# A change to a kernel

A Trainium2 kernel in raw Bass. Each change is traced through the code before it is run; then its result is given, and at the end why.

## The inputs

From the reference program:

~~~python
kernel_name = 'mk_cond_seq_d2_seqx_r2_331cf4'
~~~

The reference program's inputs, by name, type and shape:

~~~text
x: float32 [4, 1024, 512]
cond_1024: float32 [4, 512]
L0_cond_ln_g: float32 [512]
L0_cond_ln_b: float32 [512]
L0_cond_Wg: float32 [512, 512]
L0_cond_bg: float32 [512]
L0_cond_Wb: float32 [512, 512]
L0_cond_bb: float32 [512]
L0_cond_Wqkv: float32 [1536, 512]
L0_cond_bqkv: float32 [1536]
L0_cond_Wp: float32 [512, 512]
L0_cond_bp: float32 [512]
L0_cond_W1: float32 [2048, 512]
L0_cond_b1: float32 [2048]
L0_cond_W2: float32 [512, 2048]
L0_cond_b2: float32 [512]
L1_cond_g1: float32 [512]
L1_cond_w_ada1: float32 [1024, 512]
L1_cond_b_ada1: float32 [1024]
L1_cond_w_qkv: float32 [1536, 512]
L1_cond_b_qkv: float32 [1536]
L1_cond_w_proj: float32 [512, 512]
L1_cond_b_proj: float32 [512]
L1_cond_g2: float32 [512]
L1_cond_w_ada2: float32 [1024, 512]
L1_cond_b_ada2: float32 [1024]
L1_cond_w_fc1: float32 [2048, 512]
L1_cond_b_fc1: float32 [2048]
L1_cond_w_fc2: float32 [512, 2048]
L1_cond_b_fc2: float32 [512]
~~~

## The kernel

This version passes the check below. Parts that the changes do not touch are left out, as marked.

~~~python
from contextlib import ExitStack
from itertools import islice
import concourse.bass as bass
from concourse import mybir
FP32, BF16, F32R = mybir.dt.float32, mybir.dt.bfloat16, mybir.dt.float32r
ALU = mybir.AluOpType
ACT = mybir.ActivationFunctionType
AX = mybir.AxisListType
P = 128
B, T, D = 4, 1024, 512
H, HD = 16, 32
FF = 2048
TT = T // P
KC = D // P
FC = FF // P
HALF = 512
NJ = 4
NQ = H // NJ
STEPS = 8
CHUNKS = 16
# ... lines 21 to 27 left out
TERNARY = [("ada1", KC, 2 * D), ("ada2", KC, 2 * D), ("qkv", KC, 3 * D), ("proj", KC, D),
# ... lines 29 to 32 left out
PIECES = [[(W_AT[name], a, c, *SHAPES[name]) for name in names for _, k, n in [TERNARY[W_AT[name]]]
# ... lines 34 to 38 left out
class Chain:
    def __init__(self, eng, sem, start=0, total=None):
        self.eng, self.sem, self.start, self.total, self.n = eng, sem, start, total, 0
    def mark(self, ins):
        self.n += 1
        return ins.then_inc(self.sem, 1)
# ... lines 45 to 67 left out
    for _ in range(n):
        pe.matmul(bank[:, 0:P], ident, ident, start=True, stop=True)
# ... lines 70 to 82 stand in the diff
    ST_CREDIT = NJ * CHUNKS
    EXP_CREDIT = 4
# ... lines 85 to 100 left out
    SET = NJ + 1 + 1 + 2 * (3 + 1)
# ... lines 102 to 104 left out
    PRELUDE = CHUNKS - 2
    def __init__(self, nc, ctx, sems, name, scale, out_scale, ident, stage, staged, values, tok, ps, prior=None, apart=False):
        sb = lambda n, s, d: ctx.enter_context(nc.sbuf_tensor(name + n, s, d))
        sem = lambda n: sems.new(name + n)
# ... lines 109 to 111 left out
        self.st_ring, self.mx_ring = ring(CHUNKS + 14), ring(2 * CHUNKS + 10)
# ... lines 113 to 124 left out
        self.s_load = [sem(f"load{j}") for j in range(NJ)]
        self.s_m = [sem(f"m{j}") for j in range(NJ)]
        self.s_st = sem("st")
# ... lines 128 to 140 left out
        self.s_otr = sem("otr")
        self.s_rec = sem("rec_ok")
# ... lines 143 to 149 stand in the diff
        self.sum_at = -(-nc.sbuf_base // 32) * 32
        self.sum = sb("sum", [P, self.NS, HALF], FP32)
        self.ones = sb("unit", [P, HD], FP32)
        self.ots = sb("ots", [P, 2, HALF], FP32)
        self.mxs = sb("mxs", [P, 2, CHUNKS], FP32)
# ... lines 155 to 159 left out
        self.one = sb("one", [P, 1], FP32)
    def setup_pool(self, pool):
# ... lines 162 to 165 left out
        for j in range(NJ):
# ... lines 167 to 177 left out
    def credits_pe(self, pe):
        pe.sem_inc(self.s_st, self.ST_CREDIT)
# ... lines 180 to 199 left out
        for dst, at, src in ((self.q, 0, self.qh), (self.q, 1, self.qh), (self.q, 2, self.ql),
                             (self.k, 0, self.kh), (self.k, 1, self.kl), (self.k, 2, self.kh)):
# ... lines 202 to 207 left out
    def first_loads(self, sp, b, some=range(3)):
        for j in some:
            self.load(sp, b, H * b + j, 0, j)
    def run_sp(self, sp, b, late, after, extra=None, ready=None):
# ... lines 212 to 291 left out
        at = CHUNKS * k + c
# ... lines 293 to 302 left out
        at = CHUNKS * k + n
# ... lines 304 to 308 left out
    def values_round(self, pe, E, r):
# ... lines 310 to 319 left out
        for c, (half, kt) in enumerate(self.VALUES[r]):
# ... lines 321 to 324 left out
            mm = pe.matmul(self.ot[half % 2][HD * c:HD * (c + 1), :], weights, tile, start=r == rounds[0], stop=r == rounds[-1])
        mm.then_inc(self.s_pv, 1)
    def out_transpose(self, pe, U, u):
        pe.wait_ge(self.s_ots, U + 1 + 1)
        for t in range(4):
            for c in range(P // HD):
                mm = pe.matmul(self.ot[u][HD * c:HD * (c + 1), t * (HD + 1):(t + 1) * (HD + 1)],
# ... lines 332 to 336 left out
    def run_pe(self, pe, b, extra=None):
# ... lines 338 to 389 left out
    def run_act(self, act, b, extra=None, upper=None, lower=None):
        def head(i, k, N, ok, steps):
            for s in range(steps):
                if k == 0 and s == 4 and upper:
                    upper()
                if s == 3 and ok(k - 1):
                    for u in (1,) if k % 2 else (0, 1):
                        self.out_copy(act, 2 * N - 2 + u, self.pair(b, i, k - 1), (k - 1) % 2, u)
                if s == 7 and ok(k) and k % 2 == 0:
                    self.out_copy(act, 2 * N, self.pair(b, i, k), 0, 0)
                if ok(k):
                    for r in range(2):
                        if k == 0 and s < 4 and lower:
                            lower(2 * s + r)
                        self.exp(act, k, N, self.pair(b, i, k - 1), s, r)
                if s == 4 and ok(k + 1):
                    self.m_row(act, N + 1, (k + 1) % NJ, 1)
                if extra:
                    extra(k, s)
        self.loop(b, head)
# ... lines 410 to 436 left out
    def run_dve(self, dve, b, spare, extra=None):
# ... lines 438 to 457 left out
def layer0(nc, ins, mod, x_in, x_out, ss1, ident, ps):
    ctx, sems = ExitStack(), Semaphores(nc)
    with ctx:
        sb = lambda n, s, d: ctx.enter_context(nc.sbuf_tensor("a_" + n, s, d))
        sem = lambda n: sems.new("a_" + n)
        def shared(name, shape, other, wanted):
            at = -(-nc.sbuf_base // 32) * 32
            return sb(name, shape, FP32), nc.alloc_sbuf_tensor_at("a_" + other, wanted, F32R, offset=at)
        keep = Pending.shared = ExitStack()
        def kept(name, shape, other, wanted):
            at = -(-nc.sbuf_base // 32) * 32
            return keep.enter_context(nc.sbuf_tensor(name, shape, FP32)), nc.alloc_sbuf_tensor_at("a_" + other, wanted, F32R, offset=at)
        Pending.xv, h_lo = kept("xv", [P, TT, D], "h_lo", [P, TT, KC, P])
        Pending.tok, h_hi = kept("tok", [P, TT, D], "h_hi", [P, KC, T])
        xv, tok, h_lo, h_hi = Pending.xv[:, :, :], Pending.tok[:, :, :], h_lo[:, :, :, :], h_hi[:, :, :]
        Pending.stage_at = nc.sbuf_base
        stage = Pending.stage = [keep.enter_context(nc.sbuf_tensor(n, [P, KC, T], F32R)) for n in ("qh", "ql", "kh", "kl")]
        s_hi, s_lo = sem("hi"), sem("lo")
        att = Pending.att = Attention(nc, keep, sems, "a_", 1.0, float(D) ** -0.5, ident, stage, (s_hi, s_lo), xv, tok, ps)
        am1 = Pending.am1 = keep.enter_context(nc.sbuf_tensor("am1", [P, 5, TT], FP32))
        Pending.own_at = -(-nc.sbuf_base // 32) * 32
        w, w_lo = shared("w", [P, KC, 3 * D], "w_lo", [P, KC, 3 * D])
        next_w = Pending.w = nc.alloc_sbuf_tensor_at("a_next_w", [P, KC, 3 * D], BF16, offset=Pending.own_at)
        next_wp = Pending.wp = nc.alloc_sbuf_tensor_at("a_next_wp", [P, KC, D], BF16, offset=Pending.own_at + 6 * KC * D)
# ... lines 482 to 495 left out
        part = sb("part", [P, len(PIECES), max(len(g) for g in PIECES)], FP32)
# ... lines 497 to 505 stand in the diff
        c4 = late[1][0:B, 0:D]
        vrow = late[1][0:ROWS, D:D + P]
        gb_rows = late[1][0:B, 2 * D:4 * D].rearrange("b (i d) -> b i d", i=2)
# ... lines 509 to 515 left out
        s_w, s_late = sem("w_in"), sem("late_in")
        s_x, s_res = sem("x_in"), sem("res_in")
# ... lines 518 to 523 left out
        s_ghi, s_glo, s_ones = sem("w_hi"), sem("w_lo"), sem("ones")
        s_gin, s_gout = [sem(f"w_hi_in{g}") for g in range(5)], [sem(f"w_hi_out{g}") for g in range(5)]
# ... lines 526 to 531 stand in the diff
        s_w0 = sem("w_in_first")
        s_small, s_wg, s_wb, s_unit, s_cd, s_cb, s_vt_ps = (sem(n) for n in ("small", "wg_in", "wb_in", "unit_ok", "cd", "cb", "vec_t"))
        s_gb, s_mod0, s_mt0, s_rows0, s_pro = (sem(n) for n in ("gb", "mod0", "mod0_t", "rows0", "v_pro"))
        s_mout, s_wl, s_wsum, s_tot, s_inv, s_wr = (sem(n) for n in ("mout", "wl", "wsum", "tot", "inv_ok", "wr"))
        s_vw, s_clip, s_tern, s_wout = (sem(n) for n in ("v_weights", "clip", "tern", "wout"))
        s_emb, s_ve, s_mode, s_mte, s_rowse = (sem(n) for n in ("emb", "v_emb", "mod_e", "mod_e_t", "rows_e"))
        s_g1_in, s_sd2, s_v1, s_n1, s_n2 = (sem(n) for n in ("g1_in", "sd2", "v_next", "n1", "n2"))
# ... lines 539 to 543 left out
        Y_BANK = (3, 4, 5, 0, 1, 2, 6, 7)
        tail_home = lambda b, t: ps[:, Y_BANK[t], :] if t < 6 or b == B - 1 else xs[:, t, :]
        FRONT_BANK = lambda b: Y_BANK if b else tuple(range(UN))
        EXACT = lambda b: (7,) if b else (4, 5, 6, 7)
        exacts = lambda b, n: 4 * min(b, 1) + max(b - 1, 0) + sum(i < n for i in EXACT(b))
        TOKENS = [(k, c) for c in range(2) for k in range(KC - 1)] + [(KC - 1, 0), (KC - 1, 1)]
# ... lines 550 to 556 stand in the diff
        pflat = att.p[:, :, :].rearrange("p a n -> p (a n)")
        junk = att.ots[:, :, :].rearrange("p u n -> p (u n)").bitcast(BF16)
        piece = lambda b, j: pflat[:, PIECE * j:PIECE * (j + 1)] if b == 0 else pflat[:, 2 * PIECE + j % 2 * PIECE:2 * PIECE + (j % 2 + 1) * PIECE]
        done = lambda b: sum(len(g) for g in PIECES[:b])
# ... lines 561 to 570 left out
        sums = nc.alloc_sbuf_tensor_at("a_w_hi", [P, 2 * T], F32R, offset=att.sum_at)
        HOMES = [att.q[3][:, :], att.k[3][:, :], sums[:, 0:T], sums[:, T:2 * T]]
# ... lines 573 to 605 left out
        with nc.Block() as block:
            @block.sync
            def _(sp):
# ... lines 609 to 619 left out
                def load_hi(g):
                    for i in range(2) if g == KC else (g,):
                        sp.wait_ge(s_gout[g], 32 if g == KC else 16)
                        sp.dma_start(HOMES[i].bitcast(FP32), Pending.w_hi[:, (KC if g == KC else 0) + i, :]).then_inc(s_gin[g], 16)
                def first(b):
                    for lo, landed in ((0, s_x0), (4, s_x)):
                        sp.dma_start(xn[:, lo:lo + 4, :], x_in[lo * P:(lo + 4) * P, :].rearrange("(t p) d -> p t d", p=P)).then_inc(landed, 16)
                    sp.dma_start(cT[:, :, :], ins["cT"].rearrange("(k p) b -> p k b", p=P)).then_inc(s_ct, 16)
                    for i, (n, landed) in enumerate((("wgT", s_wg), ("wbT", s_wb))):
                        sp.dma_start(wgb[:, i, :, :], ins[n].rearrange("(k p) n -> p k n", p=P)).then_inc(landed, 16)
                    sp.dma_start(c4, ins["c"]).then_inc(s_small, 16)
                    for name, n in VECTORS:
                        sp.dma_start(vrow[ROW[name]:ROW[name] + n, :], ins[name].rearrange("(k p) -> k p", p=P)).then_inc(s_small, 16)
                    wt = ins["wqkvT"].rearrange("(k p) n -> p k n", p=P)
                    for m in (0, KC):
                        sp.dma_start(w[:, :, m * P:(m + 1) * P], wt[:, :, m * P:(m + 1) * P]).then_inc(s_w0, 16)
                    sp.dma_start(bqk[:, :], ins["bqk"]).then_inc(s_w, 16)
                    for lo, hi in ((P, D), (D + P, 3 * D)):
                        sp.dma_start(w[:, :, lo:hi], wt[:, :, lo:hi]).then_inc(s_w, 16)
                    sp.dma_start(bv[:, :], rows(ins["bv"], P)).then_inc(s_w, 16)
# ... lines 640 to 642 left out
                def quantized(b):
                    if b < B - 1:
                        sp.wait_ge(s_wout, 16 * (2 + done(b + 1) - done(1) + 2))
                        weights(b + 1, (0, 1))
                    for t in range(TT) if b < B - 1 else ():
                        sp.wait_ge(s_q1, TT * b + t + 1)
                        sp.dma_start(Pending.xq[b, :, t, :], bits(b)[t]).then_inc(s_qout, 16)
                    sp.wait_ge(s_dq, b + 1)
                    sp.dma_start(Pending.dq_col[b, :, :], am1[:, 4, :]).then_inc(s_qout, 16)
                    sp.wait_ge(s_dqrow, b + 1)
                    sp.dma_start(Pending.dq_row[b, :].rearrange("(t p) -> t p", p=P), dq_t).then_inc(s_qout, 16)
                def batch(b, last):
# ... lines 655 to 667 stand in the diff
                            sp.dma_start(next_wp[:, :, :], wq["proj"]).then_inc(s_next, 16)
# ... lines 669 to 674 stand in the diff
                        load_hi(3)
                        sp.wait_ge(s_qk, 2 * UN * b + 8)
# ... lines 677 to 685 left out
                    att.load_m(sp, H * b, 0)
                    att.run_sp(sp, b, late, after, ready=ready)
# ... lines 688 to 693 stand in the diff
                        for g in range(3):
# ... lines 695 to 700 stand in the diff
                        sp.wait_ge(s_wsum, done(b + 1) + 2)
                        weights(b + 1, (2, 3))
                    for t in range(TT):
                        sp.wait_ge(s_x1, TT * b + t + 1 + 1)
                        sp.dma_start(x_out[bass.ds(b * T + t * P, P), :], xs[:, t, :]).then_inc(s_store, 16)
                    if last:
                        quantized(b)
                sp.sem_inc(s_store, 16)
                batches(sp, first, batch)
# ... lines 710 to 717 stand in the diff
                def shift(b):
                    pool.wait_ge(s_g1_in, 16 * (b + 1))
                    for t in range(TT):
                        pool.wait_ge(s_n1, TT * (b + 1))
# ... lines 722 to 727 stand in the diff
                        pool.wait_ge(s_tern, done(b) + n + 1)
                        pool.dma_start(wq[TERNARY[i][0]][:, a:a + k, c:c + cols],
                                       ternary(b, j).rearrange("p (k n) -> p k n", k=k)).then_inc(s_wout, 16)
                    if b == 0:
                        pool.wait_ge(s_rowse, 1)
                        for i in range(2):
                            pool.dma_start(mods[i + 1].rearrange("b i (k p) -> (b i k) p", p=P),
                                           mod_t[2 * B * KC * i:2 * B * KC * (i + 1), :]).then_inc(s_wout, 16)
# ... lines 736 to 739 left out
                    pool.wait_ge(s_vp, TT * (b + 1))
                    pool.memset(att.k[3][96:98, :].bitcast(FP32), 1.0).then_inc(s_ones, 1)
# ... lines 742 to 748 stand in the diff
                    if last:
                        pool.wait_ge(s_g1_in, 16 * (b + 1))
                    for t in range(TT + 4 if last else TT + 1):
                        if t < TT:
                            pool.wait_ge(s_zt, TT * b + t + 1)
                            pool.wait_ge(s_xb, TT * b + t + 1)
                            pool.tensor_tensor(h1[:, t, :], h1[:, t, :], mod_r[:, 1, :], ALU.add).then_inc(s_hb, 1)
                        if 1 <= t <= TT:
                            pool.wait_ge(s_gm, TT * b + t)
                            pool.wait_ge(s_hb, TT * b + t)
                            pool.tensor_tensor(xs[:, t - 1, :], xs[:, t - 1, :], h1[:, t - 1, :], ALU.add).then_inc(s_x1, 1)
                        if last and t >= 4:
# ... lines 761 to 766 stand in the diff
                def front(b, some):
                    for n in some:
# ... lines 769 to 783 left out
                        for i in range(4):
                            mm = pe.transpose(ps[:, FRONT_BANK(b)[n], i * P:(i + 1) * P], xn[:, 4 * c + i, k * P:(k + 1) * P], ident)
                        mm.then_inc(s_tr, 1)
                def tokens(b, i):
                    k, c = TOKENS[i]
                    if i == 0:
                        pe.wait_ge(att.s_mxr, CHUNKS * H * (b + 1) + att.MX_CREDIT)
                    if i < EARLY:
                        pe.wait_ge(att.s_o, 2 * H * b + 2 * NJ * (KC - 1) + 2)
# ... lines 793 to 816 stand in the diff
                    pe.wait_ge(s_dq, b + 1)
                    pe.transpose(dq_ps, am1[:, 4, :], ident).then_inc(s_dqt, 1)
                def first(b):
                    busy(pe, ident, ps[:, 6, :], 40)
                    pe.wait_ge(s_ct, 16)
                    for i, landed in enumerate((s_wg, s_wb)):
# ... lines 823 to 825 left out
                        for k in range(KC):
                            mm = pe.matmul(gb_row_ps[:, i, :], cT[:, k, :], wgb[:, i, k, :], start=k == 0, stop=k == KC - 1)
                        mm.then_inc(s_gb, 1)
                    pe.wait_ge(s_small, 16 * (1 + len(VECTORS)))
                    pe.transpose(vec_ps, vrow, ident[0:ROWS, 0:ROWS]).then_inc(s_vt_ps, 1)
                    for i in range(2):
                        pe.wait_ge(s_gbc, i + 1)
                        for c in range(KC):
                            mm = pe.transpose(gb_ps[:, i, c, :], gb_rows[:, i, c * P:(c + 1) * P], ident[0:B, 0:B])
                    mm.then_inc(s_gbt, 1)
# ... lines 836 to 838 left out
                def batch(b, last):
# ... lines 840 to 844 left out
                    for v in range(2 * UN + TT):
# ... lines 846 to 857 left out
                        for i, (hw, hh) in enumerate(((True, True), (False, True), (True, False))):
# ... lines 859 to 862 left out
                            for k in range(KC):
                                if v < 2 * UN:
                                    m, c = UNITS[v]
                                    lhs = group(g)[:, k, m // KC, :] if hw else w_lo[:, k, m * P:(m + 1) * P]
                                    rhs = h_hi[:, k, c * HALF:(c + 1) * HALF] if hh else h_lo[:, 4 * c:4 * c + 4, k, :]
# ... lines 868 to 871 left out
                                mm = pe.matmul(ps[:, bank(b, v), :], lhs, rhs, start=(i, k) == (0, 0), stop=(i, k) == (2, KC - 1))
                        mm.then_inc(s_qk if v < 2 * UN else s_vp, 1)
                        if 0 <= v - PRE < att.PRELUDE:
                            att.prelude_pe(pe, b, v - PRE)
                        if v == TOT_AT[b]:
                            for j, (i, _, _, _, _) in enumerate(PIECES[b]):
                                pe.wait_ge(s_wsum, done(b) + j + 1)
                                mm = pe.matmul(total(i), unit[:, :], part[:, b, j:j + 1], start=j == 0 or PIECES[b][j - 1][0] != i,
                                               stop=j + 1 == len(PIECES[b]) or PIECES[b][j + 1][0] != i)
                            mm.then_inc(s_tot, 1)
                        if b == 0 and v == EMB_AT:
                            pe.wait_ge(s_tern, len(PIECES[0]))
                            pe.wait_ge(s_inv, len(STREAMS[0]))
                            for i in range(2):
                                for c in range(2 * KC):
                                    for k in range(KC):
                                        mm = pe.matmul(emb_ps[:, i, c, :],
                                                       ternary(0, 2 * i + k // 2)[:, k % 2 * 2 * D + c * P:k % 2 * 2 * D + (c + 1) * P],
                                                       cqT[:, k, :], start=k == 0, stop=k == KC - 1)
                            mm.then_inc(s_emb, 1)
# ... lines 892 to 896 left out
                        if v == MT[b > 0]:
                            pe.wait_ge(s_rowse, 1)
                            if b:
# ... lines 900 to 905 stand in the diff
                        for t, c in PART_AT.get((k, s), ()):
                            projected(b, t, c)
                    att.run_pe(pe, b, extra)
                    tokens(b, EARLY)
                    projected(b, 2, 1)
                    tokens(b, EARLY + 1)
# ... lines 912 to 919 left out
                    else:
                        pe.wait_ge(s_n1, TT * (b + 1) - 1)
                        busy(pe, ident, ps[:, Y_BANK[0], :], 11)
                        token_scales(b)
                        busy(pe, ident, ps[:, Y_BANK[0], :], 10)
                batches(pe, first, batch)
            @block.scalar
            def _(act):
# ... lines 928 to 930 left out
                def modulate(b, some):
                    for n in some:
                        c, k = HALVES[n]
                        to, at = h_hi[:, k, c * HALF:(c + 1) * HALF], ps[:, FRONT_BANK(b)[n], :]
                        if n in EXACT(b):
                            act.wait_ge(s_trG, exacts(b, n) + 1)
                            act.activation(to, at, ACT.Copy).then_inc(s_trA, 1)
# ... lines 938 to 962 left out
                def first(b):
# ... lines 964 to 967 left out
                    for n in range(KC):
                        act.wait_ge(s_tr, n + 1)
                        act.activation(h_hi[:, n, 0:HALF], ps[:, FRONT_BANK(0)[n], :], ACT.Identity,
# ... lines 971 to 979 left out
                def batch(b, last):
                    def unit_work(v):
# ... lines 982 to 992 left out
                            act.activation(piece(b, j), piece(b, j), ACT.Identity, bias=MAGIC, scale=inv[:, i:i + 1]).then_inc(s_wr, 1)
                        if b and SCALE_AT <= v < SCALE_AT + TT // 2:
# ... lines 995 to 1000 stand in the diff
                            act.wait_ge(s_x1, TT * b + 1 - (TT - 2 if v == 1 else 0))
                        hi = stage[0] if m < KC else stage[2]
                        act.activation(hi[:, m % KC, c * HALF:(c + 1) * HALF], ps[:, bank(b, v), :], ACT.Identity,
# ... lines 1004 to 1018 left out
                    att.warm(act, b)
# ... lines 1020 to 1032 stand in the diff
                            normalize(2 * t + 1)
                        if not last and 3 <= t:
                            modulate(b + 1, (t - 3,))
                        if 1 <= t <= TT:
                            act.wait_ge(s_nm, TT * b + t)
                            act.activation(tail_home(b, t - 1), h1[:, t - 1, :], ACT.Identity, bias=nm[:, t - 1:t], scale=rs[1][:, t - 1:t]).then_inc(s_zt, 1)
# ... lines 1039 to 1041 left out
                        if 3 <= t < (TT + 3 if last else TT):
                            if not last:
                                act.wait_ge(s_wsum, done(b + 1) + (t - 2) // 2)
# ... lines 1045 to 1048 left out
                        if last and t >= 4 and t - 4 < TT:
                            act.wait_ge(s_rr, t - 3)
                            act.activation(ps[:, Y_BANK[t - 4], :], xs[:, t - 4, :], ACT.Copy, scale=r1[:, 1, t - 4:t - 3]).then_inc(s_xr, 1)
# ... lines 1052 to 1054 left out
                    if not last:
                        modulate(b + 1, range(6, UN))
                        act.wait_ge(s_wsum, done(b + 1) + 2)
# ... lines 1058 to 1063 left out
            def _(dve):
# ... lines 1065 to 1220 left out
                def batch(b, last):
                    for v in range(2 * UN + TT):
                        if v < 2 * UN:
                            m, c = UNITS[v]
                            dve.wait_ge(s_hi, 2 * UN * b + v + 1)
                            hi, lo = stage[0:2] if m < KC else stage[2:4]
                            cols = slice(c * HALF, (c + 1) * HALF)
# ... lines 1228 to 1263 left out
                        if v in TERN_AT[b]:
                            n = TERN_AT[b].index(v)
                            j = ORDER(b)[n]
                            dve.wait_ge(s_wr, done(b) + n + 1)
                            if n:
                                dve.wait_ge(s_tern, done(b) + n)
                            if b and n == 2:
                                dve.wait_ge(s_wout, 16 * (2 + done(b) - done(1) + 2))
                            dve.tensor_scalar(piece(b, j), piece(b, j), MAGIC, 1.0, ALU.subtract, ALU.min).then_inc(s_clip, 1)
                            dve.wait_ge(s_clip, done(b) + n + 1)
# ... lines 1274 to 1281 left out
                    def spare(i):
# ... lines 1283 to 1285 left out
                            if not last:
                                stats(ch, i)
# ... lines 1288 to 1299 stand in the diff
                        ch.wait()
                        dve.scalar_tensor_tensor(nmx[:, :], mv[0][:, :, 0], -1.0, rs[0][:, :], ALU.mult, ALU.mult).then_inc(s_nmx, 1)
# ... lines 1302 to 1306 left out
                    for t in range(TT + 6 if last else TT + 2):
                        if t < TT:
                            dve.wait_ge(s_y, TT * b + t + 1)
                            dve.wait_ge(s_xb, TT * b + t + 1)
                            dve.tensor_tensor(h1[:, t, :], ps[:, Y_BANK[t], :], h1[:, t, :], ALU.add).then_inc(s_h1, 1)
# ... lines 1312 to 1319 left out
                        if 2 <= t < TT + 2:
                            dve.wait_ge(s_zt, TT * b + t - 1)
                            dve.tensor_tensor(xs[:, t - 2, :], tail_home(b, t - 2), mod_r[:, 0, :], ALU.mult).then_inc(s_gm, 1)
                        if t >= 4 and not last:
                            rest(b + 1, t - 4)
                        if t < TT:
                            dve.wait_ge(s_h1, TT * b + t + 1)
                            cht.mark(dve.bn_stats(st1[:, t, :], h1[:, t, :]))
# ... lines 1328 to 1330 left out
                        if last and 5 <= t < TT + 5:
                            dve.wait_ge(s_xr, t - 5 + 1)
                            dve.tensor_tensor(xv[:, t - 5, :], ps[:, Y_BANK[t - 5], :], g1[:, 0, :], ALU.mult).then_inc(s_n1, 1)
# ... lines 1334 to 1346 left out
def layer1a(nc, ins, mod, wq, dws, x_in, x_out, ss1, ss2, ident, identb, ps):
    ctx, sems = ExitStack(), Semaphores(nc)
    with ctx:
        sb = lambda n, s, d: ctx.enter_context(nc.sbuf_tensor("b_" + n, s, d))
        sem = lambda n: sems.new("b_" + n)
        xv, tok, stage, w, wp = Pending.xv, Pending.tok, Pending.stage, Pending.w, Pending.wp
        s_hi, s_lo = sem("hi"), sem("lo")
        att = Attention(nc, ctx, sems, "b_", float(HD) ** -0.5, 1.0, ident, stage, (s_hi, s_lo), xv, tok, ps, Pending.att, apart=True)
# ... lines 1355 to 1363 left out
        late = [t[:, :, :].bitcast(FP32).rearrange("p k t -> p (k t)") for t in stage]
        xq = late[2][:, 0:2 * T].bitcast(BF16).rearrange("p (t d) -> p t d", t=TT)
        xq = [xq[:, t, :] for t in range(TT)]
        bp = late[2][:, 3 * T:3 * T + D]
        s_w, s_late, s_bv = sem("bqk_in"), sem("late_in"), sem("bv_in")
        s_x, s_dqr, s_store = sem("x_in"), sem("dqr_in"), sem("store")
        s_res = [sem(f"res_in{i}") for i in range(4)]
        s_vt, s_sc, s_rnd, s_q = sem("v_tail"), sem("sc"), sem("rnd"), sem("q")
        s_whole, s_xb, s_ss = sem("whole"), sem("xb"), sem("ss_ok")
# ... lines 1373 to 1378 left out
                 "T": (KC, sem("tt"), sem("ttc")),
# ... lines 1380 to 1383 left out
        at = lambda name, shape, dtype, offset: nc.alloc_sbuf_tensor_at("b_" + name, shape, dtype, offset=offset)
# ... lines 1385 to 1400 left out
        EARLY = 8
# ... lines 1402 to 1438 left out
        with nc.Block() as block:
            @block.sync
            def _(sp):
# ... lines 1442 to 1448 left out
                def attend(b, last):
# ... lines 1450 to 1453 left out
                    def after():
                        if last:
                            sp.wait_ge(KINDS["V"][1], TT * B)
                            sp.wait_ge(s_store, 16 * TT + 16)
                            for dst, src in ((next_x[:, 0:TT, :], x_out[0:T, :].rearrange("(t p) d -> p t d", p=P)),
                                             (next_mod[:, 0, :, :].rearrange("p i d -> p (i d)"),
                                              rows(Pending.mods[2][0, :, :].rearrange("i d -> (i d)"), P)),
                                             (next_w1[:, :, :], wq["fc1"]), (next_b1[:, :], rows(ins["b_fc1"], P)),
                                             (next_b2[:, :], rows(ins["b_fc2"], P))):
                                sp.dma_start(dst, src).then_inc(s_next, 16)
                    def extra(n):
                        if n == 5 and not last:
                            for j in range(NJ):
                                sp.wait_ge(att.s_load[j], att.LD * (NQ * b + 2))
                            front(b + 1)
# ... lines 1469 to 1500 left out
            def _(pool):
# ... lines 1502 to 1504 left out
                def work(order, nxt, tail):
# ... lines 1506 to 1510 left out
                    def rest(v):
                        pool.wait_ge(s_whole, (UN - EARLY) * nxt + v - EARLY + 1)
                        hi, lo = parts(v)
# ... lines 1514 to 1538 left out
            def _(pe):
                att.credits_pe(pe)
                def product(kind, n, out, nxt, tail):
                    if kind in "XT":
# ... lines 1543 to 1545 left out
                        for t in range(TT):
                            if kind == "T" and n == 0:
                                pe.wait_ge(s_q, TT * tail + t + 1)
                            mm = pe.transpose(out.bitcast(BF16)[:, t * P:(t + 1) * P], src[t][:, n * P:(n + 1) * P], identb)
                    else:
                        if n == 0:
                            pe.wait_ge(KINDS["T" if kind == "Y" else "X"][2], KC * ((tail if kind == "Y" else nxt) + 1))
                        for k in range(KC):
# ... lines 1554 to 1560 left out
                            mm = pe.matmul(out, lhs, rhs, start=k == 0, stop=k == KC - 1)
                    mm.then_inc(KINDS[kind][1], 1)
                def attend(b, last):
                    def extra(n, s):
                        if b and (n, s) == (0, 0):
                            pe.wait_ge(s_x2, TT * b)
                        if last:
                            return
                        e = SLOT.get((n, s))
                        if e is None:
                            return
                        if e == 0:
                            pe.wait_ge(att.s_mxr, CHUNKS * H * (b + 1) + att.MX_CREDIT)
                        if e >= 3:
                            pe.wait_ge(KINDS[FIRST[e - 3][0]][2], count(*FIRST[e - 3], b + 1, None))
                        product(*FIRST[e], ps[:, 3 + e % 3, :], b + 1, None)
# ... lines 1577 to 1601 left out
            def _(act):
# ... lines 1603 to 1624 left out
                def high(n, nxt, tail):
                    m, c = UNITS[n]
                    if n == 0:
                        act.wait_ge(s_w, 16)
                    act.wait_ge(s_qf, UN * nxt + n + 1)
                    if n == UN - 2 and tail is not None:
                        act.wait_ge(s_xb, TT * nxt + 1)
                    if n == UN - 1:
                        act.wait_ge(s_val, TT * (nxt + 1))
                    act.activation(parts(n)[0], qf(n), ACT.Identity, bias=bqk[:, m:m + 1]).then_inc(s_hi, 1)
                    if n >= EARLY:
                        act.wait_ge(s_hi, UN * nxt + n + 1)
                        act.activation(qf(n), qf(n), ACT.Identity, bias=bqk[:, m:m + 1]).then_inc(s_whole, 1)
# ... lines 1638 to 1656 left out
                def attend(b, last):
                    def extra(n, s):
                        if last:
                            return
                        if n == 14 and s >= 4:
                            transposed("X", s - 4, ps[:, 3 + (s - 4) % 3, :], b + 1, None)
                        v = (n - 15) * STEPS + s - 2
                        if 0 <= v < EARLY:
                            high(v, b + 1, None)
                        if (n, s) in SCALED_AT:
                            e = SCALED_AT[n, s]
                            scaled(e, ps[:, 3 + (KC + EARLY + e) % 3, :], b + 1, None)
# ... lines 1669 to 1673 left out
            def _(dve):
# ... lines 1675 to 1688 left out
                def largest(ch, t, part):
                    cols = slice(0, 12 * HD) if part == 0 else slice(12 * HD, D)
# ... lines 1691 to 1705 left out
                def low(v, nxt):
                    dve.wait_ge(s_hi, UN * nxt + v + 1)
                    hi, lo = parts(v)
                    dve.scalar_tensor_tensor(lo, qf(v), bqk[:, UNITS[v][0]:UNITS[v][0] + 1], hi,
                                             ALU.add, ALU.subtract).then_inc(s_lo, 1)
                tails = {}
                def attend(b, last):
                    tails["chain"] = cht = Chain(dve, s_vt, SCT * b, SCT)
                    def extra(n, s):
                        if n == 14 and 2 <= s < 6:
                            if s == 2:
                                dve.wait_ge(att.s_o, 2 * (H * b + 12) + 2)
                            for t in (2 * s - 4, 2 * s - 3):
                                largest(cht, t, 0)
                        if n >= 15 and not last:
                            v = (n - 15) * STEPS + s - 1
                            if v == 0:
                                dve.wait_ge(s_late, 16 * (b + 1))
                            if 0 <= v < EARLY:
                                dequantized("QK", v, ps[:, 3 + (KC + v) % 3, :], b + 1, None)
                            if 0 <= v - 1 < EARLY:
                                low(v - 1, b + 1)
# ... lines 1728 to 1768 left out
def layer1b(nc, ins, mod, wq, dws, x_in, out, ss2, identb, ps):
# ... lines 1770 to 1774 left out
    with ctx:
        sb = lambda n, s, d: ctx.enter_context(nc.sbuf_tensor("c_" + n, s, d))
        sem = lambda n: sems.new("c_" + n)
# ... lines 1778 to 1780 left out
        w1, w2, mod_r, x, b1, b2 = Pending.w1, Pending.w2, Pending.mod_r, Pending.x, Pending.b1, Pending.b2
        tk = sb("tk", [P, 2, D], FP32)
        xq = sb("xq", [P, 2, D], BF16)
# ... lines 1784 to 1795 left out
        one, s_one = sb("one", [P, 1], FP32), sem("one_ok")
# ... lines 1797 to 1802 left out
        s_xn, s_xm, s_xs, s_xb = sem("xn"), sem("xm"), sem("xs"), sem("xb_ok")
        s_sc, s_rnd, s_q = ([sem(f"{a}{i}") for i in range(2)] for a in ("sc", "rnd", "q"))
        s_xt, s_xtc, s_f1, s_h, s_g = sem("xt"), sem("xtc"), sem("f1"), sem("h_ok"), sem("g")
        s_turn, s_qa, s_ht, s_f2, s_o, s_st = sem("turn"), sem("q_act"), sem("ht"), sem("f2"), sem("o"), sem("store")
# ... lines 1807 to 1814 left out
        with nc.Block() as block:
# ... lines 1816 to 1851 left out
            def _(pe):
                def x_transpose(n, r):
                    pe.wait_ge(s_q[0], n + 1)
                    pe.wait_ge(s_xtc, n + 1)
                    for k in range(KC):
                        mm = pe.transpose(xt_ps[:, k * P:(k + 1) * P], xq[:, r % 2, k * P:(k + 1) * P], identb)
                    mm.then_inc(s_xt, 1)
                def fc1(quarters):
                    def stage(n, r):
                        for j in quarters:
# ... lines 1862 to 1865 left out
                            for k in range(KC):
                                mm = pe.matmul(f1[:, j, :], xqT[:, r % 2, k, :], w1[:, k, j * HALF:(j + 1) * HALF],
# ... lines 1868 to 1928 left out
                def done(i, n, k):
                    dve.wait_ge(s_v[i], CH * n + k)
# ... lines 1931 to 1980 left out
def build(nc, ins, x_in, x_out):
    ctx = ExitStack()
    with ctx:
        dram = lambda n, s, d: nc.dram_tensor(n, s, d).ap()
        mods = [dram(f"mod{i}", [B, 2, D], FP32) for i in range(3)]
        wq = {n: dram(f"wq_{n}", [P, k, c], BF16) for n, k, c in TERNARY}
        x1, x2 = dram("x1", [B * T, D], FP32), dram("x2", [B * T, D], FP32)
        ident = ctx.enter_context(nc.sbuf_tensor("ident", [P, P], FP32))
        identb = ctx.enter_context(nc.sbuf_tensor("identb", [P, P], BF16))
        dws = ctx.enter_context(nc.sbuf_tensor("dws", [P, len(TERNARY)], FP32))
# ... lines 1991 to 2003 left out
        ps = ctx.enter_context(nc.psum_tensor("ps", [P, 8, HALF], FP32))
# ... lines 2005 to 2027 left out
    ins = {n: nc.dram_tensor("in_" + n, v.shape, mybir.dt.from_np(v.dtype), kind="ExternalInput").ap()
           for n, v in arrays.items()}
# ... lines 2030 to 2033 left out
~~~

## The check

Each version is built for the chip and then run in the instruction-level simulator with its race detector on. The run must end, and the outputs must be finite and agree with the reference within bounds. A version can fail by a data race, a semaphore race, a deadlock, NaN or inf, wrong values, a read of memory that it has not written, or a refusal by the build. The simulator fills memory that was never written with NaN and refuses most reads of bytes that still belong to an earlier tile.

## Change 1, to the kernel above

~~~diff
--- before.py
+++ after.py
@@ -70,13 +70,14 @@
 def rows(ap, n):
     return ap.rearrange("(a n) -> a n", a=1).broadcast_to([n, ap.shape[0]])
 class Pending:
-    mods = wq = dws = xq = dq_row = dq_col = w_hi = None
+    mods = wq = dws = xq = dq_row = dq_col = w_hi = wp_parts = None
     shared = am1 = xv = tok = stage = att = w = wp = w1 = w2 = mod_r = x = b1 = b2 = stage_at = own_at = None
 def prepare(nc, ins, mods, wq, dws):
     Pending.mods, Pending.wq, Pending.dws = mods, wq, dws
     Pending.xq = nc.dram_tensor("xq1", [B, P, TT, D], BF16).ap()
     Pending.dq_row = nc.dram_tensor("dq1_row", [B, T], FP32).ap()
     Pending.dq_col = nc.dram_tensor("dq1_col", [B, P, TT], FP32).ap()
+    Pending.wp_parts = nc.dram_tensor("w0_proj", [P, 2 * KC * D], FP32).ap()
     Pending.w_hi = nc.dram_tensor("w0_hi", [P, 6, T], FP32).ap()
 class Attention:
     LD = 6 * 16
@@ -143,7 +144,9 @@
         self.s_o = sem("o")
         self.s_set = sem("set")
     def buffers(self, nc, sb):
+        self.q_at = -(-nc.sbuf_base // 32) * 32
         self.q = [sb(f"q{j}", [P, T], F32R) for j in range(NJ)]
+        self.k_at = -(-nc.sbuf_base // 32) * 32
         self.k = [sb(f"k{j}", [P, T], F32R) for j in range(NJ)]
         self.p = sb("p", [P, self.NP, 2 * HALF], FP32)
         self.vx = [sb(f"vx{i}", [P, TT, HD], FP32) for i in range(2)]
@@ -497,9 +500,12 @@
         inv = sb("inv", [P, len(TERNARY)], FP32)
         late = [t[:, :, :].bitcast(FP32).rearrange("p k t -> p (k t)") for t in stage]
         wp = late[0][:, 0:KC * D].rearrange("p (k n) -> p k n", k=KC)
-        mod_r = late[0][:, KC * D:(KC + 2) * D].rearrange("p (i d) -> p i d", i=2)
-        bp = late[0][:, (KC + 2) * D:(KC + 3) * D]
-        oT = late[1].rearrange("p (k t) -> p k t", k=KC)
+        wp_parts = nc.alloc_sbuf_tensor_at("a_wp_parts", [P, 2, KC, D], F32R, offset=Pending.stage_at)
+        wp_all = wp_parts[:, :, :, :].bitcast(FP32).rearrange("p i k n -> p (i k n)")
+        mod_r = nc.alloc_sbuf_tensor_at("a_mod_r", [P, 2, D], FP32, offset=att.q_at + 2 * 4 * T)[:, :, :]
+        bp = nc.alloc_sbuf_tensor_at("a_bp", [P, D], FP32, offset=att.k_at + 2 * 4 * T)[:, :]
+        oT_hi = nc.alloc_sbuf_tensor_at("a_oT_hi", [P, KC, T], F32R, offset=Pending.stage_at + 4 * KC * T)
+        oT_lo = [att.q[0], att.k[0], att.q[1], att.k[1]]
         h1 = late[2].rearrange("p (t d) -> p t d", t=TT)
         xn = late[3].rearrange("p (t d) -> p t d", t=TT)
         wgb = late[0].rearrange("p (i k n) -> p i k n", i=2, k=KC)
@@ -526,6 +532,7 @@
         s_qk, s_next = sem("qk"), sem("next_in")
         s_vp, s_val = sem("vp"), sem("val")
         s_op, s_opA, s_opD = sem("op"), sem("opA"), sem("opD")
+        s_wp, s_wphi, s_wplo, s_wpout, s_rows1 = sem("wp_in"), sem("wp_hi"), sem("wp_lo"), sem("wp_out"), sem("k_ones")
         s_y, s_xb, s_h1 = sem("y"), sem("xb"), sem("h1")
         s_var1, s_sd1, s_zt, s_hb, s_x1, s_ss = (sem(n) for n in ("var1", "sd1_ok", "zt", "hb", "x1", "ss_ok"))
         s_x0, s_ct, s_gbc, s_gbt = (sem(n) for n in ("x_in_half", "cT_in", "gb_rows", "gb_t"))
@@ -550,7 +557,9 @@
         T_BANK = (3, 4, 5, 3, 4, 5, 6, 7)
         EARLY = len(TOKENS) - 2
         TOKENS_AT = {(14, 4): 0, (14, 5): 1, (14, 7): 2, (15, 0): 3, (15, 1): 4, (15, 3): 5}
-        COPIED_AT = {(14, 5): 0, (14, 6): 1, (15, 0): 2, (15, 1): 3, (15, 2): 4, (15, 4): 5}
+        HI_AT = {(14, 5): 0, (14, 6): 1, (15, 0): 2, (15, 1): 3, (15, 2): 4, (15, 4): 5}
+        LO_AT = {(14, 6): 0, (14, 7): 1, (15, 1): 2, (15, 2): 3, (15, 3): 4, (15, 5): 5}
+        WP_AT = {(14, 1 + k): k for k in range(KC)}
         PART_AT = {(15, 4): ((0, 0),), (15, 5): ((0, 1),), (15, 7): ((0, 2),), (16, 0): ((1, 0),), (16, 1): ((1, 1),),
                    (16, 2): ((1, 2),), (16, 6): ((2, 0),)}
         mods, wq, dws = Pending.mods, Pending.wq, Pending.dws
@@ -655,13 +664,18 @@
                     def late():
                         if not last:
                             front(b + 1)
+                        if b == 0:
+                            sp.dma_start(wp, ins["wpT"].rearrange("(k p) n -> p k n", p=P)).then_inc(s_wp, 16)
+                        else:
+                            sp.wait_ge(s_wpout, 16)
+                            sp.dma_start(wp_all, Pending.wp_parts).then_inc(s_wp, 16)
+                        sp.dma_start(h1, x_in[bass.ds(b * T, T), :].rearrange("(t p) d -> p t d", p=P)).then_inc(s_res, 16)
+                    def after():
                         sp.wait_ge(s_mout, 16)
-                        sp.dma_start(h1, x_in[bass.ds(b * T, T), :].rearrange("(t p) d -> p t d", p=P)).then_inc(s_res, 16)
-                        sp.dma_start(wp, ins["wpT"].rearrange("(k p) n -> p k n", p=P)).then_inc(s_late, 16)
+                        sp.wait_ge(att.s_st, CHUNKS * (H * b + H - 1) + att.ST_CREDIT)
                         sp.dma_start(mod_r.rearrange("p i d -> p (i d)"),
                                      mod[bass.ds(b, 1), :, :].rearrange("a i d -> a (i d)").broadcast_to([P, 2 * D])).then_inc(s_late, 16)
                         sp.dma_start(bp, rows(ins["bp"], P)).then_inc(s_late, 16)
-                    def after():
                         if last:
                             sp.wait_ge(s_wout, 16 * (2 + done(2) - done(1)))
                             sp.dma_start(next_w[:, :, :], wq["qkv"]).then_inc(s_next, 16)
@@ -669,6 +683,8 @@
                     if b == 0:
                         store_hi(0)
                         store_hi(1)
+                    if b:
+                        sp.wait_ge(s_x1, TT * b + 1)
                     att.first_loads(sp, b)
                     if b:
                         sp.wait_ge(s_n2, TT * b)
@@ -688,6 +704,7 @@
                     sp.wait_ge(att.s_pv, att.ROUNDS * H // 2 * (b + 1) + att.PV_CREDIT)
                     if last:
                         sp.wait_ge(s_qout, OUTS)
+                        sp.wait_ge(s_y, TT * B)
                         for j in range(2):
                             sp.dma_start(att.q[j][:, :].bitcast(BF16), Pending.xq[0, :, 4 * j:4 * j + 4, :].rearrange("p t d -> p (t d)")).then_inc(s_next, 16)
                     if not last:
@@ -695,6 +712,8 @@
                             load_hi(g)
                         weights(b + 1, (0, 1))
                     if b == 0:
+                        sp.wait_ge(s_wplo, KC)
+                        sp.dma_start(Pending.wp_parts, wp_all).then_inc(s_wpout, 16)
                         sp.wait_ge(s_wout, 32)
                     sp.dma_start(g1.rearrange("p i d -> p (i d)"), rows(mods[1][b, :, :].rearrange("i d -> (i d)"), P)).then_inc(s_g1_in, 16)
                     if not last:
@@ -710,8 +729,15 @@
                 sp.wait_ge(s_store, 16 * TT * B + 16)
                 sp.wait_ge(s_qout, OUTS * (B - 1) + 16 * 2)
                 sp.wait_ge(s_next, 16 * 4)
+                sp.wait_ge(s_wpout, 16)
             @block.gpsimd
             def _(pool):
+                def ones_rows(b):
+                    pool.wait_ge(s_y, TT * b)
+                    pool.wait_ge(s_x1, TT * b + 1)
+                    for j in range(NJ - 1):
+                        pool.memset(att.k[j][96:98, :].bitcast(FP32), 1.0).then_inc(s_rows1, 1)
+                    pool.wait_ge(s_rows1, (NJ - 1) * b)
                 pool.memset(unit[:, :], 1.0).then_inc(s_unit, 1)
                 pool.wait_ge(s_unit, 1)
                 att.setup_pool(pool)
@@ -722,6 +748,8 @@
                         pool.tensor_tensor(buf(b)[:, t, :], buf(b)[:, t, :], g1[:, 1, :], ALU.add).then_inc(s_n2, 1)
                 def batch(b, last):
                     if b:
+                        pool.wait_ge(s_xb, TT * b)
+                        ones_rows(b)
                         shift(b - 1)
                     for n, j in enumerate(ORDER(b)) if b else ():
                         i, a, c, k, cols = PIECES[b][j]
@@ -742,7 +770,7 @@
                     pool.wait_ge(s_ones, b + 1)
                     pool.wait_ge(s_val, TT * (b + 1))
                     att.run_pool(pool, b)
-                    pool.wait_ge(s_late, 48 * (b + 1))
+                    pool.wait_ge(s_late, 32 * (b + 1))
                     pool.wait_ge(s_res, 16 * (b + 1))
                     for t in range(TT):
                         pool.tensor_tensor(h1[:, t, :], h1[:, t, :], bp, ALU.add).then_inc(s_xb, 1)
@@ -761,6 +789,8 @@
                             pool.wait_ge(s_n1, TT * b + t - 4 + 1)
                             pool.tensor_tensor(xv[:, t - 4, :], xv[:, t - 4, :], g1[:, 1, :], ALU.add).then_inc(s_n2, 1)
                 batches(pool, lambda b: None, batch)
+                pool.wait_ge(s_n2, TT * B)
+                ones_rows(B)
                 pool.wait_ge(s_wout, 16 * (2 + done(B) - done(1)))
             @block.tensor
             def _(pe):
@@ -793,24 +823,28 @@
                     else:
                         pe.wait_ge(att.s_o, 2 * H * (b + 1) + c + 1)
                     if 3 <= i < EARLY:
-                        pe.wait_ge(s_opD, EARLY * b + i - 3 + 1)
+                        pe.wait_ge(s_opD, len(TOKENS) * b + i - 3 + 1)
                     for n in range(4):
                         mm = pe.transpose(ps[:, T_BANK[i], n * P:(n + 1) * P], tok[:, 4 * c + n, k * P:(k + 1) * P], ident)
                     mm.then_inc(s_op, 1)
                 def projected(b, t, k):
                     if (t, k) == (0, 0):
-                        pe.wait_ge(s_late, 48 * (b + 1))
+                        pe.wait_ge(s_wp, 16 * (b + 1))
+                        pe.wait_ge(s_wplo, KC)
                     if t < 3 and k == 0:
-                        pe.wait_ge(s_opD, EARLY * b + 3 + t + 1)
+                        pe.wait_ge(s_opD, len(TOKENS) * b + 3 + t + 1)
                     if (t, k) == (3, 0):
                         pe.wait_ge(att.s_exp, CHUNKS * H * (b + 1) + att.EXP_CREDIT)
                     if (t, k) == (4, 0):
-                        pe.wait_ge(s_opD, EARLY * (b + 1))
+                        pe.wait_ge(s_opD, len(TOKENS) * b + EARLY)
                     if t >= 6 and k == 0:
-                        pe.wait_ge(s_opA, 2 * b + t - 6 + 1)
+                        pe.wait_ge(s_opD, len(TOKENS) * b + t + 1)
                     if t in (0, 4) and k == KC - 1:
-                        pe.wait_ge(s_opA, 2 * b + t // 4 + 1)
-                    mm = pe.matmul(ps[:, Y_BANK[t], :], oT[:, k, t * P:(t + 1) * P], wp[:, k, :], start=k == 0, stop=k == KC - 1)
+                        pe.wait_ge(s_opD, len(TOKENS) * b + EARLY + t // 4 + 1)
+                    hi, lo = oT_hi[:, k, t * P:(t + 1) * P], oT_lo[k][:, t * P:(t + 1) * P]
+                    pe.matmul(ps[:, Y_BANK[t], :], hi, wp_parts[:, 1, k, :], start=k == 0, stop=False)
+                    pe.matmul(ps[:, Y_BANK[t], :], hi, wp_parts[:, 0, k, :], start=False, stop=False)
+                    mm = pe.matmul(ps[:, Y_BANK[t], :], lo, wp_parts[:, 1, k, :], start=False, stop=k == KC - 1)
                     if k == KC - 1:
                         mm.then_inc(s_y, 1)
                 def token_scales(b):
@@ -900,6 +934,8 @@
                                 pe.wait_ge(s_dqrow, b)
                             att.m_transpose(pe, H * b, 1)
                     pe.wait_ge(s_val, TT * (b + 1))
+                    if b:
+                        pe.wait_ge(s_rows1, (NJ - 1) * b)
                     def extra(k, s):
                         if (k, s) in TOKENS_AT:
                             tokens(b, TOKENS_AT[k, s])
@@ -995,6 +1031,8 @@
                             act.wait_ge(s_sc1, b)
                             for t in (2 * (v - SCALE_AT), 2 * (v - SCALE_AT) + 1):
                                 rounded(b - 1, t)
+                    if b == 1:
+                        act.wait_ge(s_wpout, 16)
                     for v, (m, c) in enumerate(UNITS):
                         act.wait_ge(s_qk, 2 * UN * b + v + 1)
                         if b and v in (1, 5):
@@ -1020,13 +1058,22 @@
                     def normalize(t):
                         act.wait_ge(s_nmx, b + 1)
                         act.activation(xn[:, t, :], xn[:, t, :], ACT.Identity, bias=nmx[:, t:t + 1], scale=rs[0][:, t:t + 1]).then_inc(s_z, 1)
-                    att.run_act(act, b, upper=lambda: act.wait_ge(s_wout, 16 * (2 + done(b + 1) - done(1))))
+                    def high(i):
+                        k, c = TOKENS[i]
+                        act.wait_ge(s_op, len(TOKENS) * b + i + 1)
+                        act.activation(oT_hi[:, k, c * HALF:(c + 1) * HALF], ps[:, T_BANK[i], :], ACT.Copy).then_inc(s_opA, 1)
+                    def extra(k, s):
+                        if b == 0 and (k, s) in WP_AT:
+                            act.wait_ge(s_wp, 16)
+                            i = WP_AT[k, s]
+                            act.activation(wp_parts[:, 1, i, :], wp[:, i, :], ACT.Copy).then_inc(s_wphi, 1)
+                        if (k, s) in HI_AT:
+                            high(HI_AT[k, s])
+                    att.run_act(act, b, extra, upper=lambda: act.wait_ge(s_wout, 16 * (2 + done(b + 1) - done(1))))
                     if not last:
                         roots(b + 1)
                     for i in range(EARLY, len(TOKENS)):
-                        k, c = TOKENS[i]
-                        act.wait_ge(s_op, len(TOKENS) * b + i + 1)
-                        act.activation(oT[:, k, c * HALF:(c + 1) * HALF], ps[:, T_BANK[i], :], ACT.Copy).then_inc(s_opA, 1)
+                        high(i)
                     for t in range(TT + 5 if last else TT + 1):
                         if not last and t < TT // 2:
                             normalize(2 * t)
@@ -1288,12 +1335,20 @@
                         if i == TT and not last:
                             aggregate(ch)
                     def extra(k, s):
-                        if (k, s) in COPIED_AT:
-                            i = COPIED_AT[k, s]
-                            n, c = TOKENS[i]
-                            dve.wait_ge(s_op, len(TOKENS) * b + i + 1)
-                            dve.tensor_copy(oT[:, n, c * HALF:(c + 1) * HALF], ps[:, T_BANK[i], :]).then_inc(s_opD, 1)
+                        if b == 0 and (k, s - 1) in WP_AT:
+                            i = WP_AT[k, s - 1]
+                            dve.wait_ge(s_wphi, i + 1)
+                            dve.tensor_tensor(wp_parts[:, 0, i, :], wp[:, i, :], wp_parts[:, 1, i, :].bitcast(FP32), ALU.subtract).then_inc(s_wplo, 1)
+                        if (k, s) in LO_AT:
+                            low(LO_AT[k, s])
+                    def low(i):
+                        n, c = TOKENS[i]
+                        cols = slice(c * HALF, (c + 1) * HALF)
+                        dve.wait_ge(s_opA, len(TOKENS) * b + i + 1)
+                        dve.tensor_tensor(oT_lo[n][:, cols], ps[:, T_BANK[i], :], oT_hi[:, n, cols].bitcast(FP32), ALU.subtract).then_inc(s_opD, 1)
                     att.run_dve(dve, b, spare, extra)
+                    for i in range(EARLY, len(TOKENS)):
+                        low(i)
                     if not last:
                         dve.wait_ge(s_sd, b + 2)
                         ch.mark(dve.reciprocal(rs[0][:, :], sd[0][:, :]))
~~~

### Trace

**Step 1. Hunks in order.**
- `Pending` gains a DRAM tensor `wp_parts` `[P, 2*KC*D]`.
- `Attention.buffers` records `q_at` and `k_at`.
- Views move. `wp_parts` lies on stage[0], `oT_hi` on stage[1], `oT_lo` on q[0], k[0], q[1], k[1], `mod_r` on q[2] and `bp` on k[2].
- Semaphores `s_wp, s_wphi, s_wplo, s_wpout, s_rows1` are new.
- `COPIED_AT` becomes `HI_AT` (ScalarE) and `LO_AT` (VectorE), and `WP_AT` is new.
- SP: `late()` loads wp or the saved parts, and h1. `after()` loads `mod_r` and `bp` behind an `s_st` wait. New waits are on `s_x1`, `s_y`, `s_wplo` and `s_wpout`.
- Pool: `ones_rows(b)` rewrites k[0..2] rows 96:98, and `s_late` goes from 48 to 32 per batch.
- PE: waits move to `s_opD` at 8 per batch, and each product becomes three matmuls.
- ScalarE and VectorE: new `extra`, `high` and `low`.

**Step 2. Bytes of the views.** `wp_parts` is 2·4·512·4 = 16384 bytes and stage[0] is 4·1024·4 = 16384, so they coincide. `wp` is the first 2048 floats, which is `wp_parts[:, 0]`. `oT_hi` starts at `stage_at + 16384`, which is stage[1]. `mod_r` is 4096 bytes at `q_at + 8192`, exactly q[2]. `bp` is 2048 bytes at k[2]. Each q or k tensor is 4096 bytes, a multiple of 32, so the offsets hold. SBUF does not grow.

**Step 3. Splitting wp in batch 0.** SP loads `wp` and raises `s_wp` to 16. ScalarE at (14,1)..(14,4) waits for 16 and writes `wp_parts[:, 1, i]`. VectorE runs one step later, at (14,2)..(14,5), waits `s_wphi >= i + 1` and overwrites `wp[:, i]` with the low part. Does it overwrite before ScalarE has read? `dve.wait_ge(s_wphi, i + 1)` forbids that. Input and output are the same addresses in the same order, and both SBUF inputs start at partition 0, so the two-quadrant hazard is absent. Could ScalarE block at (14,1) because `late()` comes later? The position of `late` in `run_sp` is left out. It overwrites the stages, so it must follow the last head's loads, which the four-slot ring issues once head 11 is finished. Nothing printed makes it later than that.

**Step 4. Saving and reloading.** SP waits `s_wplo >= 4` and writes DRAM, and `s_wpout` reaches 16. In batch 1 ScalarE starts writing stage[0] only after `act.wait_ge(s_wpout, 16)`. The reload in `late()` for b = 1, 2, 3 waits for 16 as well. PE reads of `wp_parts` in batch b-1 precede the qk matmuls of batch b on the same queue, and MATMULs complete in program order, so `s_qk` orders the overwrite.

**Step 5. Counts of s_opD.** `TOKENS` has 6 + 2 = 8 entries, and `low` runs for all 8, six inside and two after `run_dve`. Token 3 (bank 3) waits 8b+1, which is low 0. Token 5 waits 8b+3. `projected(0,0)` waits 8b+4, so bank 3 is free of token 3. t = 1 and 2 wait 8b+5 and 8b+6. For k = 3, t = 0 waits 8b+7, which is token (3,0), and t = 4 waits 8b+8, which is (3,1). t = 6 and 7 wait 8b+7 and 8b+8 for banks 6 and 7. For b = 3 these run up to 32, and the increments total 32. All agree.

**Step 6. PSUM bank sharing.** ScalarE and VectorE now both read `T_BANK[i]`, and the Trainium skill on PSUM says even read against read collides. `low(i)` waits `s_opA >= 8b+i+1`, incremented by `high(i)` on completion, so the two reads of one bank are serial. `high(i+1)` touches another bank. When token 3 reuses bank 3, PE waits for `low(0)`. Each VectorE subtract has only one PSUM input.

**Step 7. Is there a wait cycle?** Token 0 is PE (14,4), high 0 is ScalarE (14,5), low 0 is VectorE (14,6), and PE needs it at (15,0). Token 2 is PE (14,7), high (15,0), low (15,1), and is needed at PE (15,3). Token 3 is PE (15,0), high (15,1), low (15,2), and is needed at (15,4). Token 5 is PE (15,3), high (15,4), low (15,5), and is needed at (16,6). Every arrow goes to a later step. Low 6 after `run_dve` waits for high 6, which follows `roots(b + 1)`. That input comes from `aggregate` inside `spare`, and `s_sd` is awaited after the lows. No cycle appears. The wp waits of VectorE trail ScalarE by one step; PE's `s_mxr` wait at (14,4) needs only head 15's maxima, which `m_row` wants at ScalarE (14,4) anyway.

**Step 8. Overwriting q and k.** Low 0 writes q[0] at (14,6), and head 12 was its last user. The chain `s_op` to `s_opA` to `s_opD` begins at a PE transpose issued after the scores of heads 12 and 13. q[1] and k[1] belong to head 13, so the same chain covers them. For `mod_r` and `bp`, `after()` waits `16*(16b+15)+64`. With 64 of credit that is 15 heads of scores, head 14 included, which was the last reader of q[2] and k[2].

**Step 9. Does that wait block SP?** If `after` ran before head 14's m row was loaded, it would hang. The place of the call in `run_sp` is left out. Printed lines only show it as a separate callback following `late`; this remains the open point.

**Step 10. Reloading for the next batch.** `first_loads(b)` fills q and k 0..2 after `s_x1 >= 8b+1`. SP already waited for `8(b-1)+7+2 = 8b+1` in the previous tail, so this adds no block. All x1 results imply that `mod_r`, `bp` and every `oT_lo` read are finished, since x1 follows `s_gm` and `s_hb`, which follow `s_y` and `s_xb`.

**Step 11. The ones rows.** oT_lo and bp destroy rows 96:98 of k[0..2]. `ones_rows(b)` waits `s_y >= 8b` and `s_x1 >= 8b+1`, and its batch call waits for its own `s_xb`. It writes partitions 96:98, while the loads write three blocks of 32 below. PE waits `s_rows1 >= 3b` before `run_pe`. The prelude comes earlier, but it is the max pass, which for each head runs before that head's own m row exists; its body is left out. Calls for b = 1..4 give 12, and the last serves the next layer. q rows 96:98 get their m row from `load_m`.

**Step 12. Loads and the last batch.** `s_late` now carries mod_r and bp, so 32(b+1) matches. VectorE reads `mod_r` behind `s_xb`, which Pool raises after that wait. `bp` is read by Pool only. The last batch loads xq into q[0] and q[1] after `s_y >= 32`, and `s_y` needs nothing that SP issues later. `s_next` still totals four DMAs.

**Step 13. Matmul group.** `start` is set only on the first of 12 matmuls, and `stop` on the last. Banks 3, 4 and 5 receive no other writer between the parts. Operands are all F32R, and hi·hi + hi·lo + lo·hi keeps the error small.

**Step 14. Weighing.** No certain fault was found. The riskiest new access is the `mod_r`/`bp` load into q[2] and k[2], closed by `sp.wait_ge(att.s_st, CHUNKS * (H * b + H - 1) + att.ST_CREDIT)`. The residual risk is a hang from the unseen place of `after` or `late`. The forecast is a pass.

Verdict before the run: it passes the check (chance of passing: 77 in 100).

### Result

The version passed the check. It also gave the right result on a Trainium2 chip.

## Why change 1 passed

A near version failed with a data race:

~~~text
RaceCondition: Serialization hazard (Pool instruction with Q7 core 6 writing SBUF partitions 96-111 then Pool instruction with Q7 core 0 writing SBUF partitions 96-111): the earlier instruction is Pool instruction #786 and engine Pool is only synchronized with Pool instructions through #784 when the current instruction issues; two Q7 cores both reading, or both writing, the same 16 SBUF partitions at the same time can corrupt data and hang the Pool engine (seen on trn2 hardware). Make the Pool engine wait for the earlier instruction's completion before it issues the current one.
Earlier instruction:
[cut]
~~~

From that version to this one:

~~~diff
--- before.py
+++ after.py
@@ -790,4 +790,5 @@
                             pool.tensor_tensor(xv[:, t - 4, :], xv[:, t - 4, :], g1[:, 1, :], ALU.add).then_inc(s_n2, 1)
                 batches(pool, lambda b: None, batch)
+                pool.wait_ge(s_n2, TT * B)
                 ones_rows(B)
                 pool.wait_ge(s_wout, 16 * (2 + done(B) - done(1)))
~~~

The easiest place to break is the last `ones_rows(B)`, which follows the last batch's Pool adds directly. Its `pool.memset(att.k[j][96:98, :]...)` starts at partition 96, so core 0 writes 96-111. A 128-partition add such as `pool.tensor_tensor(xv[:, t - 4, :], ...)` has core 6 on those partitions.

The rule comes from the message. The Trainium skill on GPSIMD supports its basis: consecutive Pool instructions are no barrier between Q7 cores.

The waits inside `ones_rows` name `s_y` and `s_x1`. Neither covers the final xv adds, which raise `s_n2`. The added `pool.wait_ge(s_n2, TT * B)` asks for 32: the three `shift` calls give 24 and the last batch gives 8, so every add has completed. The near version lacks only that line. Its message has core 6, then core 0, on 96-111, with #786 unsynchronised; #786 is likely one of the last xv adds.

For b = 1 to 3 the preceding adds are those of `h1` and `s_x1`. `pool.wait_ge(s_xb, TT * b)` and `pool.wait_ge(s_x1, TT * b + 1)` close both. The closing wait on `s_rows1` protects the `shift` that follows.

The trace in hindsight. The forecast was right, but no step decided the place where the near version fails. Step 11 lists the waits of `ones_rows` and counts 12 increments, yet never asks which Pool instruction precedes the memset or which cores serve 96:98; the `s_n2` wait goes unmentioned. Step 14 ranks the `mod_r`/`bp` load as riskiest, while the near run broke at the last ones rows.

The counts recompute: `s_opD` reaches 32, SP's tail wait is 8b+1, `s_rows1` ends at 12. Step 3 (place of `late()`), step 9 (place of `after`), step 7 on the maxima and step 11 on the prelude and load blocks rested on left-out lines. The pass settles the hang doubt of step 9.

To carry over. When a change adds a Pool instruction starting at a partition other than 0, find the Pool instructions before and after it and check for a completion wait or an explicit drain on each one in which a different core also reads, or also writes, the same 16 partitions, the call after the loop included.
